# Reordering of the attention pipeline's start and of its last two batches: softmax-weight transposes, spare buffers for the final read-out, first-batch maximum

A Trainium2 kernel in raw Bass, reviewed for correctness before it was run.

## The reference

~~~python
import numpy as np
import jax
import jax.numpy as jnp
def _softmax(x, axis=-1):
    return jax.nn.softmax(x, axis=axis)
def _gelu(x):
    return jax.nn.gelu(x, approximate=True)
def _silu(x):
    return jax.nn.silu(x)
def _sigmoid(x):
    return jax.nn.sigmoid(x)
def _layernorm(x, axis=-1, eps=1e-05):
    m = jnp.mean(x, axis=axis, keepdims=True)
    v = jnp.var(x, axis=axis, keepdims=True)
    return (x - m) / jnp.sqrt(v + eps)
def _scatter_add(tgt, idx, src, axis=0):
    return tgt.at[idx].add(src)
def _segment_sum(src, seg, n):
    return jax.ops.segment_sum(src, seg, n)
kernel_name = 'mk_flamingo_gated_d1_seqx_r4_30bc59'
def setup_inputs(seed: int=0):
    np.random.seed(seed)
    _w = jnp.asarray
    def _rec_inputs():
        import jax
        import jax.numpy as jnp
        _rk = jax.random.key(seed)
        x = -0.000125 + 0.9999 * jax.random.normal(jax.random.fold_in(_rk, 1), (32, 112, 512), jnp.float32)
        _lenS = 112 - jax.random.randint(jax.random.fold_in(_rk, 7), (32,), 0, max(1, 112 // 4) + 1, jnp.int32)
        _lenS2 = 375 - jax.random.randint(jax.random.fold_in(_rk, 8), (32,), 0, max(1, 375 // 4) + 1, jnp.int32)
        _ctx_2048P = jax.random.normal(jax.random.fold_in(_rk, 11), (32, 16, 512), jnp.float32)
        _ctx_2048c = jax.random.dirichlet(jax.random.fold_in(_rk, 511), 0.3 * jnp.ones((16,), jnp.float32), (32, 375))
        _ctx_2048t = jnp.einsum('bsk,bkd->bsd', _ctx_2048c, _ctx_2048P)
        _ctx_2048t = _ctx_2048t * jax.lax.rsqrt(jnp.mean(jnp.square(_ctx_2048t)) + 1e-12) * 0.953939
        ctx_2048 = -0.000514642 + 1.00011 * (_ctx_2048t + 0.3 * jax.random.normal(jax.random.fold_in(_rk, 611), (32, 375, 512), jnp.float32))
        _validS = jnp.arange(112)[None, :] < _lenS[:, None]
        _validS2 = jnp.arange(375)[None, :] < _lenS2[:, None]
        _causal = jnp.tril(jnp.ones((112, 112), dtype=bool))
        mask_BxS2_bk0 = jnp.logical_not(jnp.broadcast_to(_validS2[:, :], (32, 375)))
        _g = jax.random.normal(jax.random.fold_in(_rk, 9001), (2, 1), jnp.float32)
        _g = jnp.sign(_g) * jnp.maximum(jnp.abs(_g), 1.0) + (_g == 0) * 1.0
        g_xattn = _g[0]
        g_ffn = _g[1]
        return (x, ctx_2048, mask_BxS2_bk0, g_xattn, g_ffn)
    x, ctx_2048, mask_BxS2_bk0, g_xattn, g_ffn = _rec_inputs()
    def _L0_xattn_setup():
        import jax, jax.numpy as jnp
        import numpy as np
        key = jax.random.key(seed)
        k1, k2, k3 = jax.random.split(key, 3)
        B, S, D, M = (8, 512, 512, 128)
        hidden_states = jax.random.normal(k1, (B, S, D), dtype=jnp.float32)
        memory_tokens = jax.random.normal(k2, (B, M, D), dtype=jnp.float32)
        memory_mask = jax.random.randint(k3, (B, M), 0, 2).astype(jnp.bool_)
        return {'hidden_states': hidden_states, 'memory_tokens': memory_tokens, 'memory_mask': memory_mask}
    _L0_xattn_all = _L0_xattn_setup()
    _L0_xattn_in = {k: v for k, v in _L0_xattn_all.items() if k in ()}
    del _L0_xattn_all
    def _L0_ffn_setup():
        import jax, jax.numpy as jnp
        import numpy as np
        B, S, H, E = (4, 512, 512, 8)
        key = jax.random.key(seed)
        k1, k2, k3 = jax.random.split(key, 3)
        x = jax.random.normal(k1, (B, S, H), dtype=jnp.float32)
        Wg = jax.random.normal(k2, (H, E), dtype=jnp.float32) * 0.02
        W = jax.random.normal(k3, (E, H, H), dtype=jnp.float32) * 0.02
        b = jnp.zeros((E, H), dtype=jnp.float32)
        return {'x': x, 'Wg': Wg, 'W': W, 'b': b}
    _L0_ffn_all = _L0_ffn_setup()
    _L0_ffn_in = {k: v for k, v in _L0_ffn_all.items() if k in ('Wg', 'W', 'b')}
    del _L0_ffn_all
    return {'x': x, 'ctx_2048': ctx_2048, 'mask_BxS2_bk0': mask_BxS2_bk0, 'g_xattn': g_xattn, 'g_ffn': g_ffn, 'L0_ffn_Wg': _L0_ffn_in['Wg'], 'L0_ffn_W': _L0_ffn_in['W'], 'L0_ffn_b': _L0_ffn_in['b']}
def reference(x, ctx_2048, mask_BxS2_bk0, g_xattn, g_ffn, L0_ffn_Wg, L0_ffn_W, L0_ffn_b):
    import jax
    import jax.numpy as jnp
    def _L0_xattn_ref(hidden_states, memory_tokens, memory_mask):
        import jax, jax.numpy as jnp
        import numpy as np
        B, S, D = hidden_states.shape
        scale = 1.0 / jnp.sqrt(jnp.asarray(D, hidden_states.dtype))
        scores = jnp.einsum('bsd,bmd->bsm', hidden_states, memory_tokens) * scale
        neg_inf = jnp.asarray(-1e+30, scores.dtype)
        scores = jnp.where(memory_mask[:, None, :], scores, neg_inf)
        attn = jax.nn.softmax(scores, axis=-1)
        readout = jnp.einsum('bsm,bmd->bsd', attn, memory_tokens)
        valid_b = jnp.any(memory_mask, axis=-1)
        out = jnp.where(valid_b[:, None, None], readout, jnp.zeros_like(readout))
        return out
    def _L0_ffn_ref(x, Wg, W, b):
        import jax, jax.numpy as jnp
        import numpy as np
        B, S, H, E = (4, 512, 512, 8)
        logits = jnp.einsum('bsh,he->bse', x, Wg)
        probs = jax.nn.softmax(logits, axis=-1)
        idx = jnp.argmax(probs, axis=-1)
        onehot = jax.nn.one_hot(idx, E, dtype=x.dtype)
        combine = onehot * probs
        y = jnp.einsum('bsh,ehd->bsed', x, W) + b
        out = jnp.einsum('bsed,bse->bsd', y, combine)
        return out
    x = x + jnp.tanh(g_xattn[0]) * _L0_xattn_ref(_layernorm(x, axis=-1), ctx_2048, mask_BxS2_bk0)
    x = x + jnp.tanh(g_ffn[0]) * _L0_ffn_ref(_layernorm(x, axis=-1), L0_ffn_Wg, L0_ffn_W, L0_ffn_b)
    return x
_drawn_inputs = setup_inputs
def setup_inputs(seed=0):
    import zlib
    import numpy as np
    out = dict(_drawn_inputs(seed))
    spreads = {'L0_ffn_b': (0.0, 0.409)}
    factors = {}
    for name, (base, spread) in spreads.items():
        noise = np.random.default_rng([zlib.crc32(name.encode()), seed]).standard_normal(out[name].shape)
        drawn = base * np.exp(spread * noise) if base else spread * noise
        out[name] = jnp.asarray(drawn.astype(out[name].dtype))
    for name, factor in factors.items():
        out[name] = (out[name] * factor).astype(out[name].dtype)
    return out
~~~

## The kernel before

This version passed the check below.

Parts that the change does not touch are left out, as marked.

~~~python
from contextlib import ExitStack
import concourse.bass as bass
from concourse import mybir
F32 = mybir.dt.float32
F32R = mybir.dt.float32r
BF16 = mybir.dt.bfloat16
I32 = mybir.dt.int32
U32 = mybir.dt.uint32
U8 = mybir.dt.uint8
ALU = mybir.AluOpType
ACT = mybir.ActivationFunctionType
AX = mybir.AxisListType
P = 128
EPS = 1e-5
MASKED = -float(2**104)
TURN = 4
class Stage:
    def __init__(self, eng, name, shift):
        self.eng, self.reg = eng, eng.alloc_register(name)
        eng.reg_mov(self.reg, TURN + shift + 1)
    def number(self, j):
        return j.at + 1 if j.turn is None else self.eng.snap(self.reg)
# ... lines 23 to 25 left out
class Count:
    def __init__(self, at, turn=None):
        self.at, self.turn = at, turn
    def plus(self, n):
# ... lines 30 to 38 left out
    def slot(self, slots):
        return self.at % slots
    def at_least(self, n):
        least = self.at if self.turn is None else TURN + self.at
        assert self.turn is None or least >= n
        return least >= n
    def within(self, n):
        return self.turn is not None or 0 <= self.at < n
def loop_end(last):
    return (last - 4) // TURN * TURN
def run(eng, first, last, body, loop_from=TURN):
    loop_to = loop_end(last)
    for n in range(first, loop_from):
# ... lines 52 to 57 left out
def build(nc, x, ctx, mask, g_attn, g_ffn, w_gate, w_exp, b_exp, out):
    B, S, D = x.shape
    M = ctx.shape[1]
    E = w_gate.shape[1]
    N = B * S
    KC = D // P
    MC = 3
    MP = M // MC
    ME = M + M % 2
    SCALE = 1.0 / float(D) ** 0.5
    REGION = 4096
    TILES = (N + E * (P - 1)) // P
    TAIL = loop_end(B + 2)
    SNAP = TAIL - 2
    EARLY = -(-(SNAP * S - E * (P - 1)) // P) // TURN * TURN
    NO_TOKEN = N
    LIST = E * REGION + P
    FILL = 64
# ... lines 76 to 78 left out
    mid = nc.dram_tensor("mid_rows", (N + 1, D), F32, kind="Internal").ap()
    mask_rows = nc.dram_tensor("mask_rows", (B, M), BF16, kind="Internal").ap()
    lst = nc.dram_tensor("token_list", (LIST, 4), F32, kind="Internal").ap()
    with ExitStack() as stack:
        def sb(name, shape, dt=F32):
            return stack.enter_context(nc.sbuf_tensor(name, shape, dt))
        def ps(name):
            return stack.enter_context(nc.psum_tensor(name, [P, 512], F32))
        def sem(name):
            return stack.enter_context(nc.semaphore(name))
# ... lines 89 to 175 left out
        put = sb("put", [P, 4], U32)
        rows, res = ctx_sb[:, 0:4, 0, :], ctx_sb[:, 0:4, 1, :]
        rn = w_raw
        rnT_hi, rnT_lo = (part[:, :, :].rearrange("p k m -> p (k m)")[:, 0:2 * D].rearrange("p (a d) -> p a d", a=2)
                          for part in (ctxT_hi, ctxT_lo))
        ctx_ps = [ps("ctx_ps0"), ps("ctx_ps1")]
        score_ps = [ps("score_ps0"), ps("score_ps1")]
        read_ps = ps("read_ps")
        prob_ps = ps("prob_ps")
        xT_ps = prob_ps
        x2T_ps = ps("x2T_ps")
        small_ps = ps("small_ps")
        lg_ps = small_ps[0:S, P:P + E]
        rank_ps = small_ps[0:S, P + E:P + 2 * E]
        valid_ps = small_ps[:, 256:256 + B]
        count_ps = prob_ps[0:1, KC * S:KC * S + E]
        row_ps = ctx_ps
        y_ps = score_ps
        gate_ld, wg_ld, b_ld, mask_ld = sem("gate_ld"), sem("wg_ld"), sem("b_ld"), sem("mask_ld")
        w_ld = [sem(f"w_ld{i}") for i in range(2)]
        w_hi_ok, w_lo_ok = sem("w_hi_ok"), sem("w_lo_ok")
        x_ld = [sem(f"x_ld{i}") for i in range(4)]
        ctx_ld = [sem(f"ctx_ld{i}") for i in range(4)]
        mask_in = [sem(f"mask_in{i}") for i in range(4)]
        fill_st, zero_st, mask_mv, b_mv = sem("fill_st"), sem("zero_st"), sem("mask_mv"), sem("b_mv")
        mid_st = [sem(f"mid_st{i}") for i in range(2)]
        list_st = [sem(f"list_st{i}") for i in range(4)]
        list_ld = [sem(f"list_ld{i}") for i in range(4)]
        row_ld = [sem(f"row_ld{i}") for i in range(4)]
        out_st = [sem(f"out_st{i}") for i in range(4)]
# ... lines 206 to 214 left out
        xnT_hi_ok = sem("xnT_hi_ok")
        score_mm, max_ok, nbias_ok, pr_ok = sem("score_mm"), sem("max_ok"), sem("nbias_ok"), sem("pr_ok")
        prT_mm, prT_ok, read_mm = sem("prT_mm"), sem("prT_ok"), sem("read_mm")
        rinv_ok, rscale_ok, x2_ok = sem("rinv_ok"), sem("rscale_ok"), sem("x2_ok")
        st2_ok, mv2_ok, ve2_ok, rs2_ok, xn2_ok, id_ok = (
            sem(n) for n in ("st2_ok", "mv2_ok", "ve2_ok", "rs2_ok", "xn2_ok", "id_ok"))
        xn2T_mm, xn2T_ok, lg_mm = sem("xn2T_mm"), sem("xn2T_ok"), sem("lg_mm")
        lmax_ok, lsh_ok, lsum_ok, key_ok, kmax_ok, hot_ok = (
            sem(n) for n in ("lmax_ok", "lsh_ok", "lsum_ok", "key_ok", "kmax_ok", "hot_ok"))
        linv_ok, scale_ok, rank_mm, acc_ok, posm_ok, posf_ok, pos_ok = (
            sem(n) for n in ("linv_ok", "scale_ok", "rank_mm", "acc_ok", "posm_ok", "posf_ok", "pos_ok"))
        count_mm, count_ok, early_map_step, late_map_step, early_map_ok, late_map_ok = (
            sem(n) for n in ("count_mm", "count_ok", "early_map_step", "late_map_step", "early_map_ok", "late_map_ok"))
        rnT_hi_ok = sem("rnT_hi_ok")
        take_ok, put_ok, rn_ok, rnT_mm, rnT_ok, y_mm, y_ok = (
            sem(n) for n in ("take_ok", "put_ok", "rn_ok", "rnT_mm", "rnT_ok", "y_mm", "y_ok"))
        CONSTS = 16
# ... lines 232 to 263 left out
        def _(sp):
            def load(j):
                sp.dma_start(x_sb[:, j.slot(4), :], x_rows[bass.ds(j.times(S), S), :]).then_inc(x_ld[j.slot(4)], 16)
                sp.dma_start(ctx_sb[0:MP, j.slot(4), :, :],
                             ctx[bass.ds(j.times(1), 1), :, :].rearrange("o (c p) d -> p (o c) d", c=MC)
# ... lines 269 to 302 left out
            def batch(i):
                if i.plus(2).within(B):
                    sp.wait_ge(w_lo_ok, i.times(1, 1))
                    load_w(i.plus(2))
                sp.wait_ge(x2_ok, i.times(1, 1))
                sp.dma_start(mid[bass.ds(i.times(S), S), :], x2[:, :]).then_inc(mid_st[i.slot(2)], 16)
                if i.plus(4).within(B):
                    load(i.plus(4))
# ... lines 311 to 318 left out
            for s in range(4):
                sp.wait_ge(list_st[s], 16 * ((SNAP - s + 3) // 4))
            sp.wait_ge(early_map_ok, 2)
            for t in range(4):
# ... lines 323 to 336 left out
        def _(pool):
            pool.memset(ident[:, :], 0.0).then_inc(const, 1)
            pool.memset(ones_bf[:, :], 1.0).then_inc(const, 1)
            pool.memset(ones[:, :], 1.0).then_inc(const, 1)
# ... lines 341 to 352 left out
            def split(w):
                pool.tensor_tensor(w_lo[:, bass.ds(w.times(D), D)], w_raw[:, w.slot(2), :],
                                   w_hi[:, bass.ds(w.times(D), D)].bitcast(F32), ALU.subtract).then_inc(w_lo_ok, 1)
            def stats1(j):
                a = j.slot(2)
                if j.at_least(2):
# ... lines 359 to 385 left out
            def file(j):
                now = filing.number(j)
                pool.wait_ge(pos_ok, now)
                pool.wait_ge(scale_ok, now)
                filing.begin(j)
                pool.indirect_dma_start(lst, bass.IndirectOffsetOnAxis(pos[:, j.slot(4):j.slot(4) + 1], 0),
# ... lines 392 to 401 left out
            pool.affine_select(out=acc[:, :], in_=acc_f[:, :], compare_op=ALU.is_ge, fill=0.0, base=-(P - 1),
                               pattern=[[0, E]], channel_multiplier=1).then_inc(acc_ok, 1)
            pool.affine_select(out=upto[:, :, :], in_=ones[0:1, 0:E * E].rearrange("o (f e) -> o f e", e=E),
                               compare_op=ALU.is_ge, fill=0.0, base=0,
# ... lines 406 to 441 left out
            def gather(t):
                b = t.slot(4)
                now = gathering.number(t)
                if t.at_least(4):
                    pool.wait_ge(y_ok, now - 4)
                elif t.at == 0:
                    for s in range(2):
                        pool.wait_ge(mid_st[s], 16 * (SNAP // 2))
                if not t.at_least(4):
                    pool.wait_ge(read_mm, B - 3 + t.at)
                pool.wait_ge(take_ok, now)
                gathering.begin(t)
                source = mid[0:SNAP * S, :] if t.turn is None and t.at < 2 * TURN else mid
                pool.indirect_dma_start(rows[:, b, :], None, source,
                                        bass.IndirectOffsetOnAxis(take[:, b:b + 1], 0)).then_inc(row_ld[b], 16)
            def scatter(t):
                b = t.slot(4)
                now = scattering.number(t)
                pool.wait_ge(put_ok, now)
                pool.wait_ge(y_ok, now)
                scattering.begin(t)
                pool.indirect_dma_start(out, bass.IndirectOffsetOnAxis(put[:, b:b + 1], 0), res[:, b, :], None,
                                        bounds_check=N - 1, oob_is_err=False).then_inc(out_st[b], 16)
            def tile(i):
                if i.plus(4).within(TILES):
                    gather(i.plus(4))
                if i.within(TILES):
                    scatter(i)
            def batch_and_tiles(i):
                batch(i)
                at = i.at if i.turn is None else 0
                if at == B - 2:
                    tile(Count(-4))
                    tile(Count(-3))
                if at == B:
                    tile(Count(-1))
                    tile(Count(0))
            run(pool, -3, B + 2, batch_and_tiles)
            pool.wait_ge(zero_st, 16)
            for s in range(2):
                pool.wait_ge(mid_st[s], 16 * (B // 2))
            run(pool, 2, TILES, tile)
        @block.scalar
        def _(act):
            act.wait_ge(gate_ld, 32)
            act.activation(gate_th[:, :], gate_in[:, :], ACT.Tanh).then_inc(th_ok, 1)
            def ctx_part(j, k):
                act.wait_ge(ctxT_mm, j.times(4, k + 1))
                if k == 0 and j.at_least(1):
                    act.wait_ge(score_mm, j.times(1))
                act.activation(ctxT_hi[:, k, 0:M], ctx_ps[k % 2][:, 0:M], ACT.Copy).then_inc(ctxT_hi_ok, 1)
            def tile(t):
                act.wait_ge(rnT_mm, t.times(1, 1))
                if t.at_least(2):
                    act.wait_ge(y_mm, t.times(1, -1))
                act.activation(rnT_hi[:, t.slot(2), :], row_ps[t.slot(2)][:, :], ACT.Copy).then_inc(rnT_hi_ok, 1)
            def turned_weights(j):
                act.wait_ge(prT_mm, j.times(1, 1))
                if j.at_least(1):
                    act.wait_ge(read_mm, j.times(1))
                act.activation(prT[:, :, :].rearrange("p c s -> p (c s)"), prob_ps[0:MP, 0:MC * S], ACT.Copy
                               ).then_inc(prT_ok, 1)
            def turned_x(j):
                act.wait_ge(xnT_mm, j.times(1, 1))
                if j.at_least(1):
                    act.wait_ge(score_mm, j.times(1))
                act.activation(xnT_hi[:, :, :].rearrange("p k s -> p (k s)"), xT_ps[:, 0:KC * S],
                               ACT.Copy).then_inc(xnT_hi_ok, 1)
            def apply1(j):
                a = j.slot(2)
                act.wait_ge(nm1_ok, j.times(1, 1))
                if j.at_least(1):
                    act.wait_ge(xnT_mm, j.times(1))
                act.activation(xn[:, :], x_sb[:, j.slot(4), :], ACT.Identity, bias=ln1[:, a, 1:2],
                               scale=ln1[:, a, 0:1]).then_inc(xn_ok, 1)
            def batch(i):
                at = i.at if i.turn is None else 0
                ahead, soon, gated = i.plus(1), i.plus(2), i.plus(-1)
                if at in (B, B + 1):
                    tile(Count(0 if at == B else 2))
                if at == B - 1:
                    turned_weights(i)
                if soon.within(B):
                    apply1(soon)
                j = i.plus(-2)
                if j.within(B):
                    act.wait_ge(lsh_ok, j.times(1, 1))
                    act.activation(lexp[:, :], lsh[:, j.slot(2), :], ACT.Exp,
                                   accum_out=lsum[:, j.slot(2):j.slot(2) + 1]).then_inc(lsum_ok, 1)
                if i.within(B) and at != B - 1:
                    turned_weights(i)
                if soon.within(B):
                    ctx_part(soon, 0)
                    ctx_part(soon, 1)
                if at == B:
                    tile(Count(1))
                if gated.within(B):
                    act.wait_ge(xn2T_mm, gated.times(1, 1))
                    if gated.at_least(1):
                        act.wait_ge(lg_mm, gated.times(1))
                    act.activation(xn2T[:, :, :].rearrange("p k s -> p (k s)"), x2T_ps[:, 0:KC * S], ACT.Copy
                                   ).then_inc(xn2T_ok, 1)
                if soon.within(B):
# ... lines 545 to 552 left out
                        turned_x(soon)
                if ahead.within(B):
                    a = ahead.slot(2)
                    act.activation(w_hi[:, bass.ds(ahead.times(D), D)], w_raw[:, a, :], ACT.Copy
                                   ).then_inc(w_hi_ok, 1)
                    act.wait_ge(nbias_ok, ahead.times(1, 1))
                    if ahead.at_least(1):
                        act.wait_ge(prT_mm, ahead.times(1))
                    if ahead.at_least(2):
                        act.wait_ge(rinv_ok, ahead.times(1, -1))
                    act.activation(pr[:, :], score_ps[a][0:S, 0:M], ACT.Exp, bias=nbias[:, a:a + 1], scale=SCALE,
                                   accum_out=psum_row[:, a:a + 1]).then_inc(pr_ok, 1)
            run(act, -2, B + 2, batch)
            run(act, 3, TILES, tile)
        @block.vector
        def _(dve):
            dve.wait_ge(mask_ld, 16)
            dve.tensor_scalar(mask_add[:, :], mask_u8[:, :], -1.0, -MASKED, ALU.add, ALU.mult).then_inc(mask_ok, 1)
            dve.tensor_reduce(any_valid[:, :], mask_u8[:, :], AX.X, ALU.max).then_inc(mask_ok, 1)
            aggregating1 = Stage(dve, "aggregating1", 3)
            aggregating2 = Stage(dve, "aggregating2", -1)
            def stats1(j):
                a = j.slot(2)
                dve.wait_ge(x_ld[j.slot(4)], j.rounds(4) * 16 + 16)
                dve.bn_stats(st1[:, a, :], x_sb[:, j.slot(4), :]).then_inc(st1_ok, 1)
            def aggregate1(j):
                a = j.slot(2)
                now = aggregating1.number(j)
                if j.at_least(2):
                    dve.wait_ge(nm1_ok, j.times(1, -1))
                dve.wait_ge(st1_ok, now)
                aggregating1.begin(j)
                dve.bn_aggr(mv1[:, a, :], st1[:, a, :]).then_inc(mv1_ok, 1)
            def which_valid():
                dve.wait_ge(mask_ok, 2)
                dve.wait_ge(const, 7)
                dve.tensor_scalar(any_diag[:, :], ident[0:B, 0:B], any_valid[:, :], None, ALU.mult).then_inc(any_ok, 1)
                dve.wait_ge(valid_mm, 1)
                dve.wait_ge(th_ok, 1)
                dve.tensor_scalar(gv[:, :], valid_ps, gate_th[:, 0:1], None, ALU.mult).then_inc(gv_ok, 1)
            def split_biases():
# ... lines 594 to 601 left out
                dve.wait_ge(b_ok, 4)
                dve.tensor_copy(b_part[2][:, :], b_rest[1]).then_inc(b_ok, 1)
                dve.wait_ge(gv_ok, 1)
                dve.wait_ge(const, 11)
                dve.wait_ge(acc_ok, 1)
            def residual(j):
                a = j.slot(2)
                if j.at_least(1):
                    before = j.plus(-1)
                    dve.wait_ge(mid_st[before.slot(2)], before.rounds(2) * 16 + 16)
                dve.wait_ge(rscale_ok, j.times(1, 1))
                dve.wait_ge(read_mm, j.times(1, 1))
                dve.scalar_tensor_tensor(x2[:, :], read_ps[0:S, :], rscale[:, a:a + 1], x_sb[:, j.slot(4), :],
                                         ALU.mult, ALU.add).then_inc(x2_ok, 1)
            def stats2(j):
                dve.wait_ge(x2_ok, j.times(1, 1))
                dve.bn_stats(st2[:, j.slot(2), :], x2[:, :]).then_inc(st2_ok, 1)
            def aggregate2(j):
                now = aggregating2.number(j)
                if j.at_least(2):
                    dve.wait_ge(rs2_ok, j.times(1, -1))
                dve.wait_ge(st2_ok, now)
                aggregating2.begin(j)
                dve.bn_aggr(mv2[:, j.slot(2), :], st2[:, j.slot(2), :]).then_inc(mv2_ok, 1)
            def choose(j, part):
# ... lines 627 to 630 left out
                elif part == 1:
                    dve.wait_ge(lmax_ok, j.times(1, 1))
                    if j.at_least(2):
                        dve.wait_ge(lsum_ok, j.times(1, -1))
                    dve.tensor_scalar(lsh[:, a, :], lg_ps, lmax[:, :], None, ALU.subtract).then_inc(lsh_ok, 1)
# ... lines 636 to 639 left out
                elif part == 3:
                    dve.wait_ge(key_ok, j.times(1, 1))
                    dve.tensor_reduce(kmax[:, :], key[:, :], AX.X, ALU.max).then_inc(kmax_ok, 1)
                else:
                    dve.wait_ge(kmax_ok, j.times(1, 1))
                    dve.tensor_scalar(hot[:, a, :], key[:, :], kmax[:, :], None, ALU.is_equal).then_inc(hot_ok, 1)
            def place(j):
                a, b = j.slot(2), j.slot(4)
                dve.wait_ge(rank_mm, j.times(1, 1))
                dve.tensor_tensor(posm[:, :], rank_ps, hot[:, a, :], ALU.mult).then_inc(posm_ok, 1)
                dve.tensor_tensor(acc[0:S, :], acc[0:S, :], hot[:, a, :], ALU.add).then_inc(acc_ok, 1)
                dve.wait_ge(lsum_ok, j.times(1, 1))
                dve.reciprocal(linv[:, :], lsum[:, a:a + 1]).then_inc(linv_ok, 1)
# ... lines 653 to 660 left out
            def take_rows(t):
# ... lines 662 to 664 left out
                dve.tensor_copy(take[:, t.slot(4):t.slot(4) + 1],
                                li[:, bass.ds(t.times(1), 1), 0:1].rearrange("p o c -> p (o c)")).then_inc(take_ok, 1)
            def tile(i):
                t = i.plus(4)
                if t.within(TILES):
# ... lines 670 to 707 left out
            def read_counts(late):
                dve.wait_ge(count_mm, late + 1)
                dve.wait_ge(prT_ok, B if late else TAIL + 1)
                dve.tensor_scalar(cnt_i[:, :], count_ps, float(P - 1) if late else 0.0, None, ALU.add
                                  ).then_inc(count_ok, 1)
                dve.wait_ge(count_ok, 2 * late + 1)
                dve.tensor_scalar(til_i[:, :], cnt_i[:, :], 7, None, ALU.arith_shift_right).then_inc(count_ok, 1)
            def batch_and_tiles(i):
                at = i.at if i.turn is None else 0
                batch(i)
                if at == TAIL:
                    dve.wait_ge(count_ok, 2)
                    make_map(dve, early_step, early_map_ok, 0, 1)
                if at == TAIL + 1:
# ... lines 722 to 734 left out
            def low_part(j, k):
                dve.wait_ge(ctxT_hi_ok, j.times(4, k + 1))
                dve.tensor_tensor(ctxT_lo[:, k, 0:M], ctx_ps[k % 2][:, 0:M], ctxT_hi[:, k, 0:M].bitcast(F32), ALU.subtract
                                  ).then_inc(ctxT_ok, 1)
            def greatest(j):
                a = j.slot(2)
                dve.wait_ge(score_mm, j.times(1, 1))
                dve.tensor_reduce(nmax[:, a:a + 1], score_ps[a][0:S, 0:M], AX.X, ALU.max, negate=True
                                  ).then_inc(max_ok, 1)
            def exp_bias(j):
                a = j.slot(2)
                dve.wait_ge(max_ok, j.times(1, 1))
                if j.at_least(2):
                    dve.wait_ge(pr_ok, j.times(1, -1))
                dve.tensor_scalar(nbias[:, a:a + 1], nmax[:, a:a + 1], SCALE, None, ALU.mult).then_inc(nbias_ok, 1)
            def batch(i):
                at = i.at if i.turn is None else 0
                read, gated, soon, later = i.plus(-1), i.plus(-2), i.plus(2), i.plus(3)
                a = i.slot(2)
                if read.within(B):
                    residual(read)
                if at == B:
                    dve.wait_ge(w_lo_ok, B)
                    tile(Count(-1))
                if gated.within(B):
                    choose(gated, 0)
# ... lines 761 to 764 left out
                if i.within(B):
                    dve.wait_ge(pr_ok, i.times(1, 1))
                    dve.reciprocal(rinv[:, a:a + 1], psum_row[:, a:a + 1]).then_inc(rinv_ok, 1)
                if read.within(B):
# ... lines 769 to 771 left out
                if i.within(B):
                    dve.wait_ge(rinv_ok, i.times(1, 1))
                    dve.tensor_tensor(rscale[:, a:a + 1], rinv[:, a:a + 1], gv[0:S, bass.ds(i.times(1), 1)], ALU.mult
                                      ).then_inc(rscale_ok, 1)
                if gated.within(B):
                    choose(gated, 3)
                    choose(gated, 4)
                if at == B - 1:
                    dve.wait_ge(w_lo_ok, B - 1)
                    tile(Count(-2))
                if at == TAIL:
                    read_counts(0)
                if i.plus(1).within(B):
                    greatest(i.plus(1))
                if read.within(B):
                    apply2(read)
                if i.plus(1).within(B):
                    exp_bias(i.plus(1))
                if soon.within(B):
                    low_part(soon, 0)
                    low_part(soon, 1)
                if at == B + 1:
                    tile(Count(1))
                if gated.within(B):
                    place(gated)
                if soon.within(B) and at != -2:
                    turned_x(soon)
                if soon.within(B):
                    low_part(soon, 2)
                if later.within(B):
                    stats1(later)
                if soon.within(B):
                    low_part(soon, 3)
                if soon.within(B) and at == -2:
                    turned_x(soon)
                if later.within(B):
                    aggregate1(later)
                if at == -3:
                    which_valid()
                if at == -1:
                    split_biases()
            def turned_x(j):
                dve.wait_ge(xnT_hi_ok, j.times(1, 1))
                dve.tensor_tensor(xnT_lo[:, :, :].rearrange("p k s -> p (k s)"), xT_ps[:, 0:KC * S],
                                  xnT_hi[:, :, :].rearrange("p k s -> p (k s)").bitcast(F32), ALU.subtract
                                  ).then_inc(xnT_ok, 1)
            run(dve, -3, B + 2, batch_and_tiles)
            for n in range(2, 2 * TURN):
                tile(Count(n))
                if n == 2:
                    read_counts(1)
                    dve.wait_ge(count_ok, 4)
                    dve.wait_ge(early_map_ok, 3)
                if n < 5:
                    make_map(dve, late_step, late_map_ok, 1, n - 1)
            run(dve, 2 * TURN, TILES, tile, loop_from=2 * TURN)
        @block.tensor
        def _(pe):
            def ctx_turn(j, k, gated=None):
                if k == 0:
                    pe.wait_ge(ctx_ld[j.slot(4)], j.rounds(4) * 16 + 16)
                if k >= 2 or j.at_least(1):
                    pe.wait_ge(ctxT_ok, j.times(4, k - 1))
                for c in range(MC):
                    last = pe.transpose(ctx_ps[k % 2][:, c * MP:(c + 1) * MP],
                                        ctx_sb[0:MP, j.slot(4), c, k * P:(k + 1) * P], ident[0:MP, 0:MP])
                    if c == MC - 1:
                        last.then_inc(ctxT_mm, 1)
                    if gated is not None:
                        gate(gated, c)
            def x_turn(j):
                pe.wait_ge(xn_ok, j.times(1, 1))
                for k in range(KC):
                    last = pe.transpose(xT_ps[:, k * S:(k + 1) * S], xn[:, k * P:(k + 1) * P],
                                        ident[0:S, 0:S])
                last.then_inc(xnT_mm, 1)
            def x2_turn(j):
                pe.wait_ge(xn2_ok, j.times(1, 1))
                for k in range(KC):
                    last = pe.transpose(x2T_ps[:, k * S:(k + 1) * S], xn2[:, k * P:(k + 1) * P],
                                        ident[0:S, 0:S])
                last.then_inc(xn2T_mm, 1)
            def gate(j, k):
                if k == 0:
                    pe.wait_ge(xn2T_ok, j.times(1, 1))
                    if j.at_least(1):
                        pe.wait_ge(posm_ok, j.times(1))
                last = pe.matmul(lg_ps, xn2T[:, k, :], wg_sb[:, k, :], start=(k == 0), stop=(k == KC - 1))
                if k == KC - 1:
                    last.then_inc(lg_mm, 1)
            def scores(j):
                a = j.slot(2)
                pe.wait_ge(xnT_ok, j.times(1, 1))
                pe.wait_ge(ctxT_ok, j.times(4, 4))
                for k in range(KC):
                    pe.matmul(score_ps[a][0:S, 0:ME], xnT_hi[:, k, :], ctxT_hi[:, k, :], start=(k == 0), stop=False)
                    pe.matmul(score_ps[a][0:S, 0:ME], xnT_lo[:, k, :], ctxT_hi[:, k, :], start=False, stop=False)
                    pe.matmul(score_ps[a][0:S, 0:ME], xnT_hi[:, k, :], ctxT_lo[:, k, :], start=False, stop=False)
                pe.wait_ge(mask_in[j.slot(4)], j.rounds(4) * 16 + 16)
                pe.matmul(score_ps[a][0:S, 0:M], ones_bf[0:1, 0:S], mask_row[0:1, j.slot(4), :],
                          start=False, stop=True).then_inc(score_mm, 1)
            def ranks(j):
                a = j.slot(2)
                pe.wait_ge(hot_ok, j.times(1, 1))
                pe.wait_ge(acc_ok, j.times(1, 1))
                pe.matmul(rank_ps, ones_bf[:, 0:S], acc[:, :], start=True, stop=False)
                pe.matmul(rank_ps, before[0:S, 0:S], hot[:, a, :], start=False, stop=True).then_inc(rank_mm, 1)
            def read_out(j, c):
                a = j.slot(2)
                if c == 0:
                    pe.wait_ge(prT_ok, j.times(1, 1))
                    if j.at_least(1):
                        pe.wait_ge(x2_ok, j.times(1))
                last = pe.matmul(read_ps[0:S, :], prT[:, c, :], ctx_sb[0:MP, j.slot(4), c, :],
                                 start=(c == 0), stop=(c == MC - 1))
                if c == MC - 1:
                    last.then_inc(read_mm, 1)
            def tile(i):
                if i.turn is None and i.at == 0:
                    pe.wait_ge(early_map_ok, 2)
                if i.within(TILES):
                    expert = pe.value_load(tile_expert[0:1, bass.ds(i.times(1), 1)], min_val=0, max_val=E - 1)
                t = i.plus(1)
                if t.within(TILES):
                    a = t.slot(2)
                    pe.wait_ge(rn_ok, t.times(1, 1))
                    if t.at_least(2):
                        pe.wait_ge(rnT_ok, t.times(1, -1))
                    for k in range(KC):
                        last = pe.transpose(row_ps[a][:, k * P:(k + 1) * P], rn[:, a, k * P:(k + 1) * P], ident[:, :])
                    last.then_inc(rnT_mm, 1)
                t = i
                if t.within(TILES):
                    a = t.slot(2)
                    pe.wait_ge(rnT_ok, t.times(1, 1))
                    if t.at_least(2):
                        pe.wait_ge(y_ok, t.times(1, -1))
                    for k in range(KC):
                        chunk = bass.ds(expert * (KC * D) + k * D, D)
                        hi, lo = rnT_hi[:, a, k * P:(k + 1) * P], rnT_lo[:, a, k * P:(k + 1) * P]
                        pe.matmul(y_ps[a][:, :], hi, w_hi[:, chunk], start=(k == 0), stop=False)
                        pe.matmul(y_ps[a][:, :], lo, w_hi[:, chunk], start=False, stop=False)
                        pe.matmul(y_ps[a][:, :], hi, w_lo[:, chunk], start=False, stop=False)
                    pe.matmul(y_ps[a][:, :], b_pick[:, bass.ds(expert, 1), :].rearrange("q o p -> q (o p)"), b_rows[:, :],
                              start=False, stop=True).then_inc(y_mm, 1)
            def count():
                pe.matmul(count_ps, ones_bf[0:S, 0:1], acc[0:S, :], start=True, stop=True).then_inc(count_mm, 1)
            def batch(i):
                if i.turn is None and i.at == B:
                    pe.wait_ge(w_lo_ok, B)
                    pe.wait_ge(pick_ok, 4)
                    pe.wait_ge(b_mv, 48)
                    tile(Count(0))
                if i.turn is None and i.at == B + 1:
                    tile(Count(1))
                at = i.at if i.turn is None else 0
                scored, now, turned, gated = i.plus(1), i, i.plus(2), i.plus(-1)
                if at == -1:
                    ctx_turn(turned, 0)
                    ctx_turn(turned, 1)
                if scored.within(B):
                    scores(scored)
                if now.within(B):
                    pe.wait_ge(pr_ok, now.times(1, 1))
                    if at == TAIL:
                        pe.wait_ge(acc_ok, SNAP + 1)
                        count()
                    if at == TAIL + 1:
                        pe.wait_ge(count_ok, 1)
                    for c in range(MC):
                        last = pe.transpose(prob_ps[0:MP, c * S:(c + 1) * S], pr[:, c * MP:(c + 1) * MP],
                                            ident[0:S, 0:S])
                    last.then_inc(prT_mm, 1)
                if turned.within(B) and at != -1:
                    ctx_turn(turned, 0)
                    ctx_turn(turned, 1)
                if at in (B - 2, B - 1):
                    read_out(now, 0)
                if at == B - 1:
                    read_out(now, 1)
                if i.plus(-2).within(B):
                    ranks(i.plus(-2))
                if at == B - 1:
                    read_out(now, 2)
                    tile(Count(-1))
                    now = Count(B)
                if now.within(B) and at < B - 2:
                    read_out(now, 0)
                if gated.within(B):
                    x2_turn(gated)
                if turned.within(B):
                    if at != -2:
                        x_turn(turned)
                    ctx_turn(turned, 2)
                    ctx_turn(turned, 3, gated if gated.within(B) else None)
                    if at == -2:
                        x_turn(turned)
                if gated.within(B):
                    for k in range(MC if turned.within(B) else 0, KC):
                        gate(gated, k)
                if now.within(B):
                    read_out(now, 1)
                    read_out(now, 2)
            pe.wait_ge(const, 7)
            if ME > M:
                pe.wait_ge(pad_ok, 2)
            pe.wait_ge(any_ok, 1)
            pe.matmul(valid_ps, ones[0:B, :], any_diag[:, :], start=True, stop=True).then_inc(valid_mm, 1)
            for n in range(-2, 0):
                batch(Count(n))
            pe.wait_ge(const, CONSTS - 3)
            pe.wait_ge(wg_ld, 16)
            pe.wait_ge(gv_ok, 1)
            run(pe, 0, B + 2, batch)
            tile(Count(2))
            pe.wait_ge(acc_ok, B + 1)
            count()
            for t in range(3, 2 * TURN):
                tile(Count(t))
            pe.wait_ge(late_map_ok, 2)
            run(pe, 2 * TURN, TILES, tile, loop_from=2 * TURN)
_INS = ["x", "ctx_2048", "mask_BxS2_bk0", "g_xattn", "g_ffn", "L0_ffn_Wg", "L0_ffn_W", "L0_ffn_b"]
def kernel(**inputs):
# ... lines 995 to 1000 left out
    for name in _INS:
# ... lines 1002 to 1005 left out
        args.append(nc.dram_tensor(f"in_{name}", a.shape, _mybir.dt.from_np(a.dtype), kind="ExternalInput").ap())
    b, s, d = inputs["x"].shape
    out = nc.dram_tensor("out_rows", (b * s, d), _mybir.dt.float32, kind="ExternalOutput").ap()
    build(nc, *args, out)
    r = _run(nc, [arrays], core_ids=[0])
    return r.results[0]["out_rows"].reshape(b, s, d)
~~~

## The change

The change shortens the drain of the attention loop. The last two batches' softmax weights are turned earlier. The last batch gets its own weight buffer (`prT_last`, a free third of context slot 0) and its own PSUM bank (`read_last_ps`, the idle score bank), so its read-out need not wait for the previous residual. The first expert tile's transposes move ahead of the remaining ranking work, and the first expert matmuls wait for the last residual. At the start, the Vector engine finishes batch 1's low parts before it takes batch 0's maximum.

~~~diff
--- before.py
+++ after.py
@@ -189,8 +189,14 @@
         rank_ps = small_ps[0:S, P + E:P + 2 * E]
         valid_ps = small_ps[:, 256:256 + B]
         count_ps = prob_ps[0:1, KC * S:KC * S + E]
         row_ps = ctx_ps
+        prT_last = ctx_sb[0:MP, 0, 2, 0:MC * S].rearrange("p (c s) -> p c s", c=MC)
+        read_last_ps = score_ps[(B - 2) % 2]
+        def weights_of(j):
+            return prT_last if j.turn is None and j.at == B - 1 else prT
+        def read_out_of(j):
+            return read_last_ps if j.turn is None and j.at == B - 1 else read_ps
         y_ps = score_ps
         gate_ld, wg_ld, b_ld, mask_ld = sem("gate_ld"), sem("wg_ld"), sem("b_ld"), sem("mask_ld")
         w_ld = [sem(f"w_ld{i}") for i in range(2)]
         w_hi_ok, w_lo_ok = sem("w_hi_ok"), sem("w_lo_ok")
@@ -496,11 +502,11 @@
                     act.wait_ge(y_mm, t.times(1, -1))
                 act.activation(rnT_hi[:, t.slot(2), :], row_ps[t.slot(2)][:, :], ACT.Copy).then_inc(rnT_hi_ok, 1)
             def turned_weights(j):
                 act.wait_ge(prT_mm, j.times(1, 1))
-                if j.at_least(1):
+                if j.at_least(1) and weights_of(j) is prT:
                     act.wait_ge(read_mm, j.times(1))
-                act.activation(prT[:, :, :].rearrange("p c s -> p (c s)"), prob_ps[0:MP, 0:MC * S], ACT.Copy
+                act.activation(weights_of(j)[:, :, :].rearrange("p c s -> p (c s)"), prob_ps[0:MP, 0:MC * S], ACT.Copy
                                ).then_inc(prT_ok, 1)
             def turned_x(j):
                 act.wait_ge(xnT_mm, j.times(1, 1))
                 if j.at_least(1):
@@ -518,18 +524,18 @@
                 at = i.at if i.turn is None else 0
                 ahead, soon, gated = i.plus(1), i.plus(2), i.plus(-1)
                 if at in (B, B + 1):
                     tile(Count(0 if at == B else 2))
-                if at == B - 1:
+                if at == B - 2:
                     turned_weights(i)
                 if soon.within(B):
                     apply1(soon)
                 j = i.plus(-2)
                 if j.within(B):
                     act.wait_ge(lsh_ok, j.times(1, 1))
                     act.activation(lexp[:, :], lsh[:, j.slot(2), :], ACT.Exp,
                                    accum_out=lsum[:, j.slot(2):j.slot(2) + 1]).then_inc(lsum_ok, 1)
-                if i.within(B) and at != B - 1:
+                if i.within(B) and at < B - 2:
                     turned_weights(i)
                 if soon.within(B):
                     ctx_part(soon, 0)
                     ctx_part(soon, 1)
@@ -561,8 +567,10 @@
                     if ahead.at_least(2):
                         act.wait_ge(rinv_ok, ahead.times(1, -1))
                     act.activation(pr[:, :], score_ps[a][0:S, 0:M], ACT.Exp, bias=nbias[:, a:a + 1], scale=SCALE,
                                    accum_out=psum_row[:, a:a + 1]).then_inc(pr_ok, 1)
+                if at == B - 2:
+                    turned_weights(Count(B - 1))
             run(act, -2, B + 2, batch)
             run(act, 3, TILES, tile)
         @block.vector
         def _(dve):
@@ -610,9 +618,9 @@
                     before = j.plus(-1)
                     dve.wait_ge(mid_st[before.slot(2)], before.rounds(2) * 16 + 16)
                 dve.wait_ge(rscale_ok, j.times(1, 1))
                 dve.wait_ge(read_mm, j.times(1, 1))
-                dve.scalar_tensor_tensor(x2[:, :], read_ps[0:S, :], rscale[:, a:a + 1], x_sb[:, j.slot(4), :],
+                dve.scalar_tensor_tensor(x2[:, :], read_out_of(j)[0:S, :], rscale[:, a:a + 1], x_sb[:, j.slot(4), :],
                                          ALU.mult, ALU.add).then_inc(x2_ok, 1)
             def stats2(j):
                 dve.wait_ge(x2_ok, j.times(1, 1))
                 dve.bn_stats(st2[:, j.slot(2), :], x2[:, :]).then_inc(st2_ok, 1)
@@ -780,13 +788,13 @@
                     dve.wait_ge(w_lo_ok, B - 1)
                     tile(Count(-2))
                 if at == TAIL:
                     read_counts(0)
-                if i.plus(1).within(B):
+                if i.plus(1).within(B) and at != -1:
                     greatest(i.plus(1))
                 if read.within(B):
                     apply2(read)
-                if i.plus(1).within(B):
+                if i.plus(1).within(B) and at != -1:
                     exp_bias(i.plus(1))
                 if soon.within(B):
                     low_part(soon, 0)
                     low_part(soon, 1)
@@ -797,12 +805,16 @@
                 if soon.within(B) and at != -2:
                     turned_x(soon)
                 if soon.within(B):
                     low_part(soon, 2)
-                if later.within(B):
+                if later.within(B) and at != -1:
                     stats1(later)
                 if soon.within(B):
                     low_part(soon, 3)
+                if at == -1:
+                    greatest(Count(0))
+                    stats1(later)
+                    exp_bias(Count(0))
                 if soon.within(B) and at == -2:
                     turned_x(soon)
                 if later.within(B):
                     aggregate1(later)
@@ -869,8 +881,14 @@
                     pe.matmul(score_ps[a][0:S, 0:ME], xnT_hi[:, k, :], ctxT_lo[:, k, :], start=False, stop=False)
                 pe.wait_ge(mask_in[j.slot(4)], j.rounds(4) * 16 + 16)
                 pe.matmul(score_ps[a][0:S, 0:M], ones_bf[0:1, 0:S], mask_row[0:1, j.slot(4), :],
                           start=False, stop=True).then_inc(score_mm, 1)
+            def turn_weights(j):
+                pe.wait_ge(pr_ok, j.times(1, 1))
+                for c in range(MC):
+                    last = pe.transpose(prob_ps[0:MP, c * S:(c + 1) * S], pr[:, c * MP:(c + 1) * MP],
+                                        ident[0:S, 0:S])
+                last.then_inc(prT_mm, 1)
             def ranks(j):
                 a = j.slot(2)
                 pe.wait_ge(hot_ok, j.times(1, 1))
                 pe.wait_ge(acc_ok, j.times(1, 1))
@@ -879,11 +897,11 @@
             def read_out(j, c):
                 a = j.slot(2)
                 if c == 0:
                     pe.wait_ge(prT_ok, j.times(1, 1))
-                    if j.at_least(1):
+                    if j.at_least(1) and read_out_of(j) is read_ps:
                         pe.wait_ge(x2_ok, j.times(1))
-                last = pe.matmul(read_ps[0:S, :], prT[:, c, :], ctx_sb[0:MP, j.slot(4), c, :],
+                last = pe.matmul(read_out_of(j)[0:S, :], weights_of(j)[:, c, :], ctx_sb[0:MP, j.slot(4), c, :],
                                  start=(c == 0), stop=(c == MC - 1))
                 if c == MC - 1:
                     last.then_inc(read_mm, 1)
             def tile(i):
@@ -905,8 +923,10 @@
                     a = t.slot(2)
                     pe.wait_ge(rnT_ok, t.times(1, 1))
                     if t.at_least(2):
                         pe.wait_ge(y_ok, t.times(1, -1))
+                    if t.turn is None and t.at < 2:
+                        pe.wait_ge(x2_ok, B)
                     for k in range(KC):
                         chunk = bass.ds(expert * (KC * D) + k * D, D)
                         hi, lo = rnT_hi[:, a, k * P:(k + 1) * P], rnT_lo[:, a, k * P:(k + 1) * P]
                         pe.matmul(y_ps[a][:, :], hi, w_hi[:, chunk], start=(k == 0), stop=False)
@@ -928,35 +948,29 @@
                 scored, now, turned, gated = i.plus(1), i, i.plus(2), i.plus(-1)
                 if at == -1:
                     ctx_turn(turned, 0)
                     ctx_turn(turned, 1)
+                if at == B - 2:
+                    turn_weights(now)
                 if scored.within(B):
                     scores(scored)
-                if now.within(B):
-                    pe.wait_ge(pr_ok, now.times(1, 1))
-                    if at == TAIL:
-                        pe.wait_ge(acc_ok, SNAP + 1)
-                        count()
-                    if at == TAIL + 1:
-                        pe.wait_ge(count_ok, 1)
-                    for c in range(MC):
-                        last = pe.transpose(prob_ps[0:MP, c * S:(c + 1) * S], pr[:, c * MP:(c + 1) * MP],
-                                            ident[0:S, 0:S])
-                    last.then_inc(prT_mm, 1)
+                if at == TAIL:
+                    pe.wait_ge(acc_ok, SNAP + 1)
+                    count()
+                if at == TAIL + 1:
+                    pe.wait_ge(count_ok, 1)
+                if now.within(B) and at < B - 2:
+                    turn_weights(now)
                 if turned.within(B) and at != -1:
                     ctx_turn(turned, 0)
                     ctx_turn(turned, 1)
-                if at in (B - 2, B - 1):
-                    read_out(now, 0)
                 if at == B - 1:
-                    read_out(now, 1)
+                    for c in range(MC):
+                        read_out(now, c)
+                    tile(Count(-1))
                 if i.plus(-2).within(B):
                     ranks(i.plus(-2))
-                if at == B - 1:
-                    read_out(now, 2)
-                    tile(Count(-1))
-                    now = Count(B)
-                if now.within(B) and at < B - 2:
+                if now.within(B) and at < B - 1:
                     read_out(now, 0)
                 if gated.within(B):
                     x2_turn(gated)
                 if turned.within(B):
@@ -965,13 +979,18 @@
                     ctx_turn(turned, 2)
                     ctx_turn(turned, 3, gated if gated.within(B) else None)
                     if at == -2:
                         x_turn(turned)
+                if at == B - 2:
+                    read_out(now, 1)
                 if gated.within(B):
                     for k in range(MC if turned.within(B) else 0, KC):
                         gate(gated, k)
-                if now.within(B):
+                if now.within(B) and at < B - 2:
                     read_out(now, 1)
+                if at == B - 2:
+                    turn_weights(scored)
+                if now.within(B) and at < B - 1:
                     read_out(now, 2)
             pe.wait_ge(const, 7)
             if ME > M:
                 pe.wait_ge(pad_ok, 2)
~~~

## The check

The check is the build for the chip, then a run in the instruction-level simulator with its race detector on. The run must end, and the outputs must be finite and agree with the reference within bounds. The ways it can end:

A. it passes
B. a data race: two accesses to the same memory (SBUF, PSUM or DRAM) that nothing orders, a PSUM bank conflict among them
C. a semaphore race: a wait that different increments can meet, or an increment or clear that is not ordered with a wait and can change what the wait sees
D. deadlock or hang: instructions wait on each other for ever, whether the build finds the cycle, the simulator stops, or the run times out
E. NaN or inf turns up in an output or on the way
F. wrong values: finite, but they differ from the reference by more than the check allows
G. a read of memory that was never written or still holds another tile's data, or an access out of bounds
H. the build refuses the kernel: no space, an operand or instruction that the hardware rules do not allow, or a check of the builder such as low-precision accumulation
I. the chip stops the program with an error

## The review, before the run

Constants: B=32, S=112, KC·S=448, MC·S=336, MP=125, TAIL=28, SNAP=26. Batches 28 to 33 are unrolled, so `at == B - 2` means batch 30.

**`prob_ps` at batch 30 (least trusted).** `xT_ps = prob_ps`, so the x transposes and the weight transposes share one bank.
- In the steady state, PE runs `scores(i+1)` before it turns weights i. Its `pe.wait_ge(xnT_ok, j.times(1, 1))` proves that DVE has read x(i+1) out of `xT_ps`.
- At batch 30, `turn_weights(now)` now stands before `scores(scored)`. Its only wait is `pr_ok >= 31`. It writes `prob_ps[0:125, 0:336]`.
- The bank then still holds x 31, written by `x_turn(31)` in PE batch 29. ACT and DVE `turned_x(31)` both read columns 0:448.
- ACT's read is safe if the partly elided block is as it appears: `turned_x(soon)` precedes the `Exp` of batch 30 in ACT's batch 29.
- DVE's batch 29 runs `exp_bias(30)`, `low_part(31,0)`, `low_part(31,1)`, `place(27)`, `turned_x(31)`, `low_part(31,2)`, `low_part(31,3)`.
- `Exp(30)` needs `nbias_ok` 31, which precedes `turned_x(31)`. ACT's `ctx_part(31,3)` needs `ctxT_mm` 128, for which PE waited only on `ctxT_ok` 126, that is `low_part(31,1)`.
- PE's latest other DVE wait is `posm_ok` 28 in `gate(28)`, the first instruction of `place(27)`.
- Each of these points lies before DVE's `turned_x(31)`. The signals after it (`xnT_ok` 32, `ctxT_ok` 127 and 128) are first awaited in `scores(31)`, now after the write.
- No visible wait on SP or Pool closes the path. DVE's read and PE's write overlap unordered.
- ACT's `turned_weights(30)` also reads this bank with no order against DVE's read. The Trainium skill's PSUM page counts a read against a read by two engines in one bank and quadrant as a collision.

**`turn_weights(31)`.** It follows `scores(31)`, and `read_out(30,0)` has waited for `prT_ok` 31. ACT has finished with `prob_ps`. Safe.

**`prT_last`.** It covers slot 0, chunk 2. Its last reader is `read_out(28)`, earlier on PE than the transposes behind `prT_mm` 32. `rows` and `res` use chunks 0 and 1. The visible code shows no other user. Safe.

**`read_last_ps`.** This is `score_ps[0]`. `pr_ok` ≥ 31 frees it from batch 30's maximum and exponent. `residual(31)` waits for `read_mm` 32. Expert tile 0 waits on the new `pe.wait_ge(x2_ok, B)`. Scores 31 use the other bank. Safe.

**`count()` before the `pr_ok` wait.** `scores(29)` has waited for `xnT_ok` 30, and `read_out(27)` for `prT_ok` 28, so the bank is quiet. `acc_ok` 27 is `place(25)`, already implied by `scores(29)`. `place(26)` needs a later `ranks(26)`. The snapshot stays exact.

**Counts.** ACT turns 30 and 31 once each; `at < B - 2` excludes the ordinary call. `prT_mm`, `prT_ok` and `read_mm` each end at 32.

**Deadlock.**
- `turn_weights(31)` needs `Exp(31)`, which needs `scores(31)` and `exp_bias(31)`, both earlier.
- `gate(29)` needs `place(28)`, whose `ranks(28)` precedes it on PE.
- `tile(Count(-1))` before `ranks(29)` needs `rn_ok` 1. The `w_lo_ok, B - 1` guard indicates that DVE produces it in `tile(Count(-2))`, which precedes `place(29)`.
- `x2_ok` 32 comes from the start of DVE batch 32 and needs from PE `read_mm` 32 and, through `place(29)` in DVE batch 31, `rank_mm` 30, both earlier in PE order than the new wait. No cycle found.

**Start-up.** `greatest(0)` now follows `low_part(1,3)`, whose ACT copy precedes `Exp(0)`. `scores(1)` uses the other bank. No cycle or overwrite found.

**Shapes and numerics.** Merging `c s` on `prT_last` is contiguous, and 512 fp32 columns fill one bank. The arithmetic is unchanged. If the overwrite won in time, x 31's low part would also be wrong, but the missing order is itself the fault.

Chances: A 16%, B 73%, C 2%, D 4%, E 0.5%, F 2%, G 1%, H 1%, I 0.5%.
Forecast: B.

## The result

The version failed with a data race.

~~~text
PsumBankConflict: PSUM bank conflict (core 0): PE WRITE(prob_ps) and the earlier DVE READ(prob_ps) both use PSUM bank 5, partitions 0-31, and nothing orders them: the earlier instruction is DVE instruction #782 and engine PE is only synchronized with DVE instructions through #776. Two engines may not access one 2048-byte PSUM bank within the same 32-partition quadrant at the same time, reads included and whether or not their bytes overlap (here partitions 0-127 on DVE and 0-124 on PE): the bank is one single-ported RAM per partition and the hardware does not arbitrate. On trn2 the NEFF runs to completion and NRT reports TRAINIUM_NC_ERROR_TYPE_PSUM_COLLISION (NRT_EXEC_COMPLETED_WITH_ERR, code 1004), a colliding read can return corrupted data and a colliding Activation or DVE write is mostly dropped; measured for every pairing of a PE write, an Activation read or write and a DVE read or write in one block, clean across quadrants and across banks. Order the two with a semaphore wait, or put them on different banks. (neuron-cc's scheduler fences such pairs, in a pass concourse does not run; Tile serializes the accesses to each PSUM bank.)
Prior Instruction I-2572 : DVE TensorTensor wait:S[xnT_hi_ok]>=32 out=[dt.float32r@xnT_lo_set:[[448, 128], [1, 448]]] in=[dt.float32@prob_ps_set:[[512, 128], [1, 448]], dt.float32@xnT_hi_set:[[448, 128], [1, 448]]] op=AluOpType.subtract  update:S[xnT_ok]++1
Current Instruction I-3916 :  PE Matmult wait:S[pr_ok]>=31 out=[dt.float32@prob_ps_set:[[512, 125], [1, 112]]] in=[dt.float32@ident_set:[[128, 112], [1, 112]], dt.float32@pr_set:[[375, 112], [1, 125]]] start_tensor_calc=True stop_tensor_calc=True is_transpose=True tile_size=(128, 128) tile_position=(0, 0) 
~~~

## The repair

A later version passed the same check. Against the failing version:

~~~diff
--- before.py
+++ after.py
@@ -944,18 +944,19 @@
                     tile(Count(0))
                 if i.turn is None and i.at == B + 1:
                     tile(Count(1))
                 at = i.at if i.turn is None else 0
                 scored, now, turned, gated = i.plus(1), i, i.plus(2), i.plus(-1)
                 if at == -1:
                     ctx_turn(turned, 0)
                     ctx_turn(turned, 1)
                 if at == B - 2:
+                    pe.wait_ge(xnT_ok, B)
                     turn_weights(now)
                 if scored.within(B):
                     scores(scored)
                 if at == TAIL:
                     pe.wait_ge(acc_ok, SNAP + 1)
                     count()
                 if at == TAIL + 1:
                     pe.wait_ge(count_ok, 1)
                 if now.within(B) and at < B - 2:
~~~

## Why

The fault is that the PE overwrites `prob_ps` in batch 30 with no order after a DVE read of the same bank. Two uses of `prob_ps` matter here. It holds the turned softmax weights, and `xT_ps = prob_ps` makes it the target of the x transposes as well.

With B = 32 the tool's two instructions can be counted out:
- The DVE subtract waits for `xnT_hi_ok` >= 32, which is `j.times(1, 1)` for j = 31. It is DVE's `turned_x(31)`, run in its batch 29 since `soon = i + 2`. It reads columns 0:448.
- The PE transpose waits for `pr_ok` >= 31, which is `turn_weights` for j = 30. It is run by `if at == B - 2: turn_weights(now)` in PE batch 30, and each of its three transposes fills 112 of columns 0:336.

The x for batch 31 was placed in the bank by `x_turn(31)` in PE batch 29. DVE still has to subtract `xnT_hi` from it to form `xnT_lo`.

In the version before, `scores(scored)` stood ahead of the transposes in every batch that runs both. For batch 31 its first wait, `pe.wait_ge(xnT_ok, j.times(1, 1))`, waits for 32. That is the increment of exactly this subtract, so a wait written for the operands of the scores also freed the bank.

The change keeps that order for `at < B - 2` and reverses it for batch 30. In batch 30 the `pr_ok` wait is then the only one between the start of the PE's batch and the transposes. `pr_ok` 31 comes from ACT's `Exp(30)`, which needs `nbias_ok` 31. `exp_bias(30)` gives that earlier in DVE batch 29 than `turned_x(31)`.

The PE's other printed DVE waits also stop short. `ctx_turn(31, 3)` waits for `ctxT_ok` 126, which is `low_part(31, 1)`. `gate(28)` waits for `posm_ok` 28, the first instruction of `place(27)`. Both come before `turned_x(31)` in DVE order.

The message agrees: the read is DVE #782, and the PE is synchronized only through #776. The rest of `place` stands between the `posm` instruction and the subtract, so #776 may be that instruction. Some of those lines are left out, so this match is not settled.

The repair adds one line, `pe.wait_ge(xnT_ok, B)`, before `turn_weights(now)`. `turned_x` increments `xnT_ok` once per batch, so 32 is reached only when the subtract for batch 31 has completed. This is a true order between the two accesses, not a way to quiet the checker.

It also settles ACT. ACT's `turned_weights(30)` waits for `prT_mm` 31, which now follows the DVE read. The later wait in `scores(31)` is already met by then.

The wait adds no cycle, since the repaired version passed. `x_turn(31)`, which feeds the subtract, is earlier in PE order.

The repair touches nothing else. `prT_last`, `read_last_ps`, the `x2_ok` wait in the expert tiles and the new start-up order all remain and passed, so none of them had to change for this check. The run stopped at its first conflict, so it does not show whether the ACT read would have been reported next.

## On a chip

Yes, when the two accesses meet in time: the Trainium skill's PSUM page says the hardware does not arbitrate a bank within a quadrant, so the run ends with status 1004 and a colliding read can return wrong data. By the code the bytes overlap too, so a PE write that lands before the subtract would spoil `xnT_lo` for batch 31 even without a collision. How often the two would meet on a chip is not shown.

## The review in hindsight

The review was right, and it named the pair that the tool reported. The deciding step was to read `xT_ps = prob_ps` as a shared bank and ask what had kept the x transposes and the weight transposes apart. It found the answer in `pe.wait_ge(xnT_ok, j.times(1, 1))` inside `scores`, and saw that batch 30 alone now turns weights before that wait.

It then closed the other routes with numbers: `nbias_ok` 31, `ctxT_ok` 126 and `posm_ok` 28 all lie before DVE's `turned_x(31)`. The tool's gap between #776 and #782 is consistent with that, though the elided lines of `place` leave the exact match open. It also cleared the two spare buffers, the increment totals and the start-up order, and the repaired version, which kept all of them, passed.

Its remark that ACT's `turned_weights(30)` is unordered against the DVE read follows from the code, but no run above reports it. The review shows no real flaw.

## What to carry to other kernels

When an instruction group is moved ahead of another on the same engine, list every wait that the group it overtakes performs. A wait written for one operand may also be the only thing that frees a shared buffer. Where one PSUM bank has more than one name, check each moved read or write against the accesses of every other engine under any of those names, with the semaphore number of that trip. A trip peeled from a loop and given its own order needs this check again, because the steady-state order does not by itself cover it.
